# A change to a kernel

A Trainium2 kernel in Tile. Each change is traced through the code before it is run; then its result is given, and at the end why.

## The inputs

From the reference program:

~~~python
kernel_name = 'mk_adj_ffn_d1_adj_256_a23c91'
def setup_inputs(seed: int = 0):
    np.random.seed(seed)
    _w = jnp.asarray
    def _rec_inputs():
        import jax
        import jax.numpy as jnp
        _gk = jax.random.key(seed)
        x = -0.000929 + 1 * jax.random.normal(jax.random.fold_in(_gk, 1), (4096, 256), jnp.float32)
        _w = (1.0 + jnp.arange(4096, dtype=jnp.float32)) ** -0.5
        _w = _w / _w.mean()
        _pij = jnp.clip(0.0078125 * _w[:, None] * _w[None, :], 0.0, 1.0)
        _a = jax.random.uniform(jax.random.fold_in(_gk, 2), (4096, 4096)) < _pij
        adj = _a.astype(jnp.int32)
        return x, adj
    x, adj = _rec_inputs()
    def _L0_gnn_setup():
        import jax, jax.numpy as jnp
        import numpy as np
        N, IN_DIM, OUT_DIM, HEADS = (4096, 256, 256, 4)
        HEAD_DIM = OUT_DIM // HEADS
        NEG_INF = -9000000000000000.0
        LN_EPS = 1e-05
        key = jax.random.key(seed)
        ks = jax.random.split(key, 8)
        x = jax.random.normal(ks[0], (N, IN_DIM), dtype=jnp.float32)
        adj = jax.random.randint(ks[1], (N, N), 0, 2, dtype=jnp.int32)
        W = jax.random.normal(ks[2], (HEADS, IN_DIM, HEAD_DIM), dtype=jnp.float32) * (1.0 / np.sqrt(IN_DIM))
        a1 = jax.random.normal(ks[3], (HEADS, HEAD_DIM), dtype=jnp.float32) * (1.0 / np.sqrt(2 * HEAD_DIM))
        a2 = jax.random.normal(ks[4], (HEADS, HEAD_DIM), dtype=jnp.float32) * (1.0 / np.sqrt(2 * HEAD_DIM))
        Wr = jax.random.normal(ks[5], (IN_DIM, OUT_DIM), dtype=jnp.float32) * (1.0 / np.sqrt(IN_DIM))
        br = jax.random.normal(ks[6], (OUT_DIM,), dtype=jnp.float32) * 0.01
        gamma = jnp.ones((OUT_DIM,), dtype=jnp.float32)
        beta = jnp.zeros((OUT_DIM,), dtype=jnp.float32)
        return {'x': x, 'adj': adj, 'W': W, 'a1': a1, 'a2': a2, 'Wr': Wr, 'br': br, 'gamma': gamma, 'beta': beta}
    _L0_gnn_all = _L0_gnn_setup()
    _L0_gnn_in = {k: v for k, v in _L0_gnn_all.items() if k in ('W', 'a1', 'a2', 'Wr', 'br', 'gamma', 'beta', )}
    del _L0_gnn_all
    def _L0_ffn_setup():
        import jax, jax.numpy as jnp
        import numpy as np
        TOP_K = 2
        key = jax.random.key(seed)
        ks = jax.random.split(key, 4)
        B, L, D, H, E = (8, 4096, 256, 1024, 8)
        s = 0.02
        return {'x': jax.random.normal(ks[0], (B, L, D), jnp.float32), 'Wg': jax.random.normal(ks[1], (D, E), jnp.float32) * s, 'bg': jnp.zeros((E,), jnp.float32), 'W1': jax.random.normal(ks[2], (E, D, H), jnp.float32) * s, 'b1': jnp.zeros((E, H), jnp.float32), 'W2': jax.random.normal(ks[3], (E, H, D), jnp.float32) * s, 'b2': jnp.zeros((E, D), jnp.float32)}
    _L0_ffn_all = _L0_ffn_setup()
    _L0_ffn_in = {k: v for k, v in _L0_ffn_all.items() if k in ('Wg', 'bg', 'W1', 'b1', 'W2', 'b2', )}
    del _L0_ffn_all
    return {
        "x": x,
        "adj": adj,
        "L0_gnn_W": _L0_gnn_in["W"],
        "L0_gnn_a1": _L0_gnn_in["a1"],
        "L0_gnn_a2": _L0_gnn_in["a2"],
        "L0_gnn_Wr": _L0_gnn_in["Wr"],
        "L0_gnn_br": _L0_gnn_in["br"],
        "L0_gnn_gamma": _L0_gnn_in["gamma"],
        "L0_gnn_beta": _L0_gnn_in["beta"],
        "L0_ffn_Wg": _L0_ffn_in["Wg"],
        "L0_ffn_bg": _L0_ffn_in["bg"],
        "L0_ffn_W1": _L0_ffn_in["W1"],
        "L0_ffn_b1": _L0_ffn_in["b1"],
        "L0_ffn_W2": _L0_ffn_in["W2"],
        "L0_ffn_b2": _L0_ffn_in["b2"],
    }
~~~

## The kernel

This version passes the check below. Parts that the changes do not touch are left out, as marked.

~~~python
from contextlib import ExitStack
import concourse.bass as bass
import concourse.tile as tile
from concourse import bass_isa, mybir
from concourse._compat import with_exitstack
from concourse.bass import ts
from concourse.masks import make_identity
F32 = mybir.dt.float32
I32 = mybir.dt.int32
BF16 = mybir.dt.bfloat16
AF = mybir.ActivationFunctionType
OP = mybir.AluOpType
AX = mybir.AxisListType
PSUM = bass.MemoryType.PSUM
P = 128
EPS = 1e-5
SLOPE = 0.2
SPREAD = 40.0
BIG = 1e30
TINY = 1e-27
CH = P
TT = 2 * CH
WT = 3 * CH
LIST = 36 * CH
def over_partitions(vec, n):
    return bass.AP(tensor=vec.tensor, offset=vec.offset, ap=[[0, P], [1, n]])
# ... lines 27 to 46 left out
):
    nc = tc.nc
    N, D = x.shape
    H, _, K = W.shape
    E, _, F = W1.shape
    NT = N // P
    DC = D // P
    FC = F // P
    B = 512
    NB = N // B
    HB = 2
    R = HB * B
    NR = N // R
    EARLY = -(-(2 * (N - R) - E * (TT - 1)) // TT)
    LATE = (2 * N + E * (TT - 1)) // TT - EARLY
    SURE, SURE_WIDE = 14, 2
    KT = -(-N // TT)
    LAG = 6
    W_1, W_2, ID, FIRST, RW = D, D + 1, D + 2, D + 3, D + 4
    TB = B // P
    HK = H * K
    Q = 32
    const = ctx.enter_context(tc.tile_pool(name="const", bufs=1))
    small = ctx.enter_context(tc.tile_pool(name="small", bufs=3))
    ident = const.tile([P, P], F32)
    make_identity(nc, ident)
    made = nc.cur_bb.bb.instructions[-1]
    lists = nc.dram_tensor("lists", [E * LIST, RW], F32, kind="Internal").ap()
    parts = nc.dram_tensor("parts", [H, N], F32, kind="Internal").ap()
    residual = nc.dram_tensor("residual", [N, D], F32, kind="Internal").ap()
    wg = const.tile([P, DC, Q], F32)
    nc.vector.memset(wg, 0.0)
    bgb = const.tile([P, E], F32)
    def numbers(name, shape, pattern, base=0, step=0):
        t = const.tile(shape, F32, name=name)
        with tc.issue_after(made):
            nc.gpsimd.iota(
                t, pattern=pattern, base=base, channel_multiplier=step,
                allow_small_or_imprecise_dtypes=True,
            )
        return t
# ... lines 88 to 92 left out
    before = const.tile([P, P], BF16)
    all1 = const.tile([P, P], BF16)
# ... lines 95 to 99 left out
    token16 = const.tile([P, 2], BF16)
    def made_of_numbers():
        nc.vector.tensor_scalar(before, ahead, 0.0, None, op0=OP.is_gt)
        nc.vector.tensor_copy(token16, token[:, :2])
    others = const.tile([CH, E], F32)
    def rows_of(mat, b):
        return mat[ts(b, B), :].rearrange("(t p) d -> p t d", p=P)
    def rstd_of(var, n, part=1.0):
        v = small.tile([P, n], F32, tag="v", name="v")
        nc.vector.tensor_scalar(v, var, part, EPS, op0=OP.mult, op1=OP.add)
        s = small.tile([P, n], F32, tag="s", name="s")
        nc.scalar.activation(s, v, AF.Sqrt)
        r = small.tile([P, n], F32, tag="r", name="r")
        nc.vector.reciprocal(r, s)
        q = small.tile([P, n], F32, tag="q", name="q")
# ... lines 115 to 119 left out
    def root_of(var, n, part=1.0):
        v = small.tile([P, n], F32, tag="v", name="v")
        nc.vector.tensor_scalar(v, var, part, EPS, op0=OP.mult, op1=OP.add)
        r = small.tile([P, n], F32, tag="r", name="r")
        nc.vector.tensor_scalar(
            r.bitcast(I32), v.bitcast(I32), -0.5, 1597463007.0, op0=OP.mult, op1=OP.add
        )
        q = small.tile([P, n], F32, tag="q", name="q")
        for _ in range(3):
# ... lines 129 to 132 left out
    def moments(src):
        mv = small.tile([P, TB, 2], F32, tag="mv", name="mv")
        for t in range(TB):
            st = small.tile([P, 6], F32, tag="st", name="st")
            nc.vector.bn_stats(st, src[:, t, :])
            nc.vector.bn_aggr(mv[:, t, :], st)
        return mv
    def sums_of(name):
        return small.tile([P, TB], F32, tag=name, name=name)
    def spread(src, total, junk):
        off = sums_of("off")
        nc.vector.tensor_scalar(off, total, -1.0 / D, None, op0=OP.mult)
        square = sums_of("square")
        for t in range(TB):
            nc.scalar.activation(
                junk[:, t, :], src[:, t, :], AF.Square, bias=off[:, t : t + 1],
                accum_out=square[:, t : t + 1],
            )
        return off, square
    moe = ctx.enter_context(tc.tile_pool(name="moe", bufs=1))
    fin = ctx.enter_context(tc.tile_pool(name="fin", bufs=1))
    ps = ctx.enter_context(tc.tile_pool(name="ps", bufs=1, space=PSUM))
    gam = fin.tile([P, D], F32)
    bet = fin.tile([P, D], F32)
    hbar = fin.tile([P, H // 2], F32)
    home = [fin]
    def large(name):
        return home[0].tile([P, TB, D], F32, tag="large", name=name, bufs=3)
    def first_large(name):
        return fin.tile([P, TB, D], F32, tag="first", name=name, bufs=2)
    def loaded(name):
        return fin.tile([P, TB, D], F32, tag="loaded", name=name, bufs=2)
    def residuals(name):
        return fin.tile([P, TB, D], F32, tag="residual", name=name, bufs=1)
    def bank(shape, name):
        return ps.tile(shape, F32, tag="bank", name=name, bufs=3)
    tiny = fin.tile([P, 1], F32)
    nc.vector.memset(tiny, TINY)
    xr0 = moe.tile([CH, 2, RW], F32)
    w10 = moe.tile([P, DC, F], F32)
    b1r = moe.tile([E * FC, P], F32)
    bT = moe.tile([P, FC, E], F32)
    def turn_biases():
        pb = bank([P, E * FC], "pb")
        nc.tensor.transpose(pb, b1r, ident[: E * FC, : E * FC])
        nc.vector.tensor_copy(bT, pb.rearrange("p (e f) -> p f e", e=E))
    plans = [moe]
    def moe_tile(name, shape, dtype=F32):
        return plans[0].tile(shape, dtype, name=name, bufs=1)
    def tables(tag, width):
        return {
# ... lines 184 to 188 left out
            "float": moe_tile(f"float{tag}", [P, 2, width]),
            "int": moe_tile(f"int{tag}", [P, 2, width], I32),
            "past": moe_tile(f"past{tag}", [P, width, E]),
            "parts": 3 if tag == "w" else 2,
            "upto": moe_tile(f"upto{tag}", [P, E]),
        }
    def whole(name, n, least):
        more = moe_tile(f"more{name}", [P, E, KT])
        less = moe_tile(f"less{name}", [P, E])
        nc.vector.tensor_scalar(less, n, least, None, op0=OP.subtract)
        nc.vector.tensor_tensor(
            more, less.unsqueeze(2).to_broadcast([P, E, KT]),
            steps.unsqueeze(1).to_broadcast([P, E, KT]), OP.is_gt,
        )
        tiles = moe_tile(f"tiles{name}", [P, E])
        nc.vector.tensor_reduce(tiles, more, AX.X, OP.add)
        return tiles
    def plan(t, width, n, tiles, used):
# ... lines 207 to 227 left out
        )
        if used is not None:
            nc.vector.tensor_tensor(
                past, own, used.unsqueeze(1).to_broadcast(wide), OP.mult
# ... lines 232 to 247 left out
        return t
    early, rest, broad = tables("e", EARLY), {}, {}
    used = moe_tile("used", [P, E])
    count = moe_tile("count", [P, 3], I32)
    def plan_early():
        n = moe_tile("ne", [P, E])
        nc.vector.tensor_tensor(n, filled, starts, OP.subtract)
        tiles = whole("e", n, TT - 0.5)
        plan(early, EARLY, n, tiles, None)
        nc.vector.tensor_tensor(used, early["upto"], tiles, OP.subtract)
        nc.vector.tensor_scalar(used, used, -1.0, float(EARLY), op0=OP.mult, op1=OP.add)
        nc.vector.tensor_scalar(used, used, 0.0, None, op0=OP.max)
        nc.vector.tensor_tensor(used, used, tiles, OP.min)
    def plan_rest():
        plans[0] = work
        rest.update(tables("r", LATE))
        broad.update(tables("w", E))
        n = moe_tile("nr", [P, E])
# ... lines 266 to 270 left out
        tiles = whole("r", left, 0.0)
# ... lines 272 to 274 left out
        nc.vector.tensor_scalar(full, tiles, 2.0, None, op0=OP.is_ge)
        nc.vector.tensor_tensor(odd, odd, full, OP.mult)
        nc.vector.scalar_tensor_tensor(tiles, odd, -2.0, tiles, op0=OP.mult, op1=OP.add)
        plan(rest, LATE, n, tiles, used)
        nc.vector.tensor_tensor(used, used, tiles, OP.add)
        plan(broad, E, n, odd, used)
        counts = moe_tile("counts", [P, 3])
        nc.vector.tensor_copy(counts[:, 0:1], rest["upto"][:, E - 1 :])
        nc.vector.tensor_copy(counts[:, 1:2], broad["upto"][:, E - 1 :])
        more = moe_tile("more", [P, 2])
        nc.vector.tensor_scalar(more[:, 0:1], counts[:, 0:1], SURE + 0.5, None, op0=OP.is_gt)
        nc.vector.tensor_scalar(
            more[:, 1:2], counts[:, 1:2], SURE_WIDE + 0.5, None, op0=OP.is_gt
        )
        nc.vector.tensor_reduce(counts[:, 2:3], more, AX.X, OP.max)
        nc.vector.tensor_copy(count, counts)
        for t, name in (rest, "r"), (broad, "w"):
            width = t["own"].shape[1]
            spare = moe_tile(f"spare{name}", [CH, width, t["parts"]])
# ... lines 294 to 309 left out
        nc.gpsimd.memset(zeros, 0.0)
        ends = moe_tile("ends", [1, E], I32)
        nc.vector.tensor_copy(ends, filled[0:1, :])
        for e in range(E):
# ... lines 314 to 322 left out
    def after(ins, other, reason):
        tc.add_manual_dep(
            ins, other.name,
            mybir.DependencyInfo(mybir.DependencyClass.Sync, mybir.DependencyReason.DATA),
            reason=reason,
        )
    last = [None]
    def queue(ins):
        if last[0] is not None:
            tc.add_manual_dep(
                ins.ins, last[0],
                mybir.DependencyInfo(
                    mybir.DependencyClass.NoSync, mybir.DependencyReason.DATA
                ),
                reason="the order of the tiles in TensorE",
            )
        last[0] = ins.ins.name
    ordered = [False]
    def order_of(ins):
        if ordered[0]:
            queue(ins)
    why = "the table holds nothing else"
    def entry(t, row, i, top):
        return nc.values_load(
            t["int"][0:1, row, i : i + 1], engines=[mybir.EngineType.SP],
            min_val=0, max_val=top, skip_runtime_bounds_check_because=why,
        )
    def load_rows_of(t, i, xr):
        rows = t["parts"] * CH
        first = entry(t, 1, i, E * LIST - WT)
        ins = nc.sync.dma_start(
            xr, lists[bass.ds(first, rows), :].rearrange("(c p) d -> p c d", p=CH)
        ).ins
        for i in listed:
            after(ins, i, "rows of the tile")
    def load_first(t, i, w1):
        e = entry(t, 0, i, E - 1)
        nc.sync.dma_start(w1, W1[bass.ds(e, 1)].rearrange("o (c p) f -> p (o c) f", p=P))
    with ExitStack() as layer:
        gat = layer.enter_context(tc.tile_pool(name="gat", bufs=1))
        wall = gat.tile([P, DC, HK + 2 * H], F32)
        wr = gat.tile([P, DC, D], F32)
        brm = gat.tile([P, D], F32)
# ... lines 366 to 376 left out
        def rest_of_loads():
            nc.gpsimd.dma_start(wg[:, :, :E], Wg.rearrange("(c p) e -> p c e", p=P))
            nc.gpsimd.dma_start(bgb, over_partitions(bg, E))
            nc.gpsimd.dma_start(gam, over_partitions(gamma, D))
            nc.gpsimd.dma_start(bet, over_partitions(beta, D))
            nc.gpsimd.dma_start(b1r, b1.rearrange("e (c p) -> (e c) p", p=P))
        all1f = gat.tile([P, P], F32)
        nc.vector.memset(all1f, 1.0)
        limit = gat.tile([P, H], F32)
        flag = gat.tile([P, 1], I32)
        def scores_weights():
# ... lines 388 to 396 left out
            sq = gat.tile([P, DC, H], F32)
            nc.vector.tensor_tensor(sq, wall[:, :, HK : HK + H], wall[:, :, HK : HK + H], OP.mult)
            pl = bank([P, H], "plim")
            for c in range(DC):
                nc.tensor.matmul(pl, all1f, sq[:, c, :], start=(c == 0), stop=(c == DC - 1))
            r, v = root_of(pl, H, 1.01 * D)
            nc.vector.tensor_tensor(limit, v, r, OP.mult)
            wide = gat.tile([P, 1], F32)
            nc.vector.tensor_reduce(wide, limit, AX.X, OP.max)
            nc.vector.tensor_scalar(flag, wide, 0.5 * SPREAD, None, op0=OP.is_gt)
        er0 = gat.tile([P, H, R], F32)
        er1 = gat.tile([P, H, R], F32)
        first_masks = er1[:, :2].rearrange("p h r -> p (h r)").bitcast(BF16)
        first_masks = first_masks.rearrange("p (t r) -> p t r", t=TB)
        ha = gat.tile([P, NT, HK], F32)
        unit = gat.tile([P, NT, H, HB + 1], F32)
        nc.gpsimd.memset(unit, 0.0)
        sums = gat.tile([P, DC, NB], F32)
        eb = gat.tile([P, NT, H], F32)
        acc = [
            [
                ps.tile([P, B], F32, tag=f"acc{half}{i}", name=f"acc{half}{i}")
# ... lines 419 to 422 left out
        den = ps.tile([P, B], F32, tag="den")
        nc.vector.memset(den, 0.0)
        turned = {}
        def norm_block(b):
            xb = loaded("xb")
            if b == 0:
                for t in range(TB):
                    nc.sync.dma_start(xb[:, t, :], x[ts(t, P), :])
            else:
                nc.sync.dma_start(xb, rows_of(x, b))
            mv = moments(xb)
            r, _ = root_of(mv[:, :, 1], TB)
            if b == 0:
                off = sums_of("off")
                step.append(nc.vector.scalar_tensor_tensor(
                    off, mv[:, :, 0], -1.0, r, op0=OP.mult, op1=OP.mult
                ).ins)
            pt = [bank([P, B], f"pt{c}") for c in range(DC)]
            for t in range(TB):
                xn = fin.tile([P, D], F32, tag="xn", name="xn", bufs=2)
                if b == 0:
# ... lines 444 to 446 left out
                    )
                else:
                    nc.vector.tensor_scalar(
                        xn, xb[:, t, :], mv[:, t, 0:1], r[:, t : t + 1],
                        op0=OP.subtract, op1=OP.mult,
                    )
                for c in range(DC):
                    nc.tensor.transpose(pt[c][:, ts(t, P)], xn[:, ts(c, P)], ident)
            xT = (first_large if b < 2 else large)("xT")
            xT = xT.rearrange("p t d -> p (t d)").rearrange("p (c i) -> p c i", c=DC)
            for c in range(DC):
# ... lines 458 to 461 left out
        def project_block(b, apart):
            xT = turned[b]
            sc = small.tile([P, TB, 2 * H], F32, tag="sc", name="sc")
# ... lines 465 to 469 left out
            for t in range(TB):
                ph = bank([P, HK + 2 * H], "ph")
                for c in range(DC):
                    nc.tensor.matmul(
                        ph, xT[:, c, ts(t, P)], wall[:, c, :],
                        start=(c == 0), stop=(c == DC - 1),
                    )
                mine = ha[:, b * TB + t, :].rearrange("p (h k) -> p h k", h=H)
                h4 = ph[:, :HK].rearrange("p (h k) -> p h k", h=H)
                if apart:
# ... lines 480 to 487 left out
                    nc.vector.tensor_tensor(
                        mine, h4, ed.unsqueeze(2).to_broadcast([P, H, K]), OP.mult
                    )
                else:
                    nc.vector.tensor_copy(sc[:, t, :], ph[:, HK:])
                    nc.scalar.copy(mine, h4)
                if t % 2 == 0:
                    pr = bank([P, 2, D], "pr")
                for c in range(DC):
                    nc.tensor.matmul(
# ... lines 498 to 506 left out
            part = small.tile([P, H, TB], F32, tag="part", name="part")
            turn = part.rearrange("p h t -> p t h")
            if apart:
                nc.scalar.activation(eb[:, here, :], cols, AF.Exp, scale=1.0 - SLOPE)
                nc.vector.tensor_scalar(turn, rows, 0.0, None, op0=OP.max)
                nc.scalar.activation(part, part, AF.Exp, scale=SLOPE - 1.0)
            else:
                nc.vector.tensor_copy(eb[:, here, :], cols)
                nc.vector.tensor_copy(turn, rows)
            store_parts(b, part, nc.scalar if b == 1 else nc.gpsimd)
        def project_first():
            sc = small.tile([P, TB, 2 * H], F32, tag="sc", name="sc")
# ... lines 519 to 530 left out
            part = small.tile([P, H, TB], F32, tag="part", name="part")
# ... lines 532 to 538 left out
            nc.scalar.activation(eb[:, :TB, :], cols, AF.Exp, scale=1.0 - SLOPE)
            step.append(stored)
            for t in range(TB):
                ins = nc.vector.tensor_tensor(
# ... lines 543 to 545 left out
                ).ins
            step.append(ins)
        def residual_first():
            rb = residuals("rb")
            for t in range(0, TB, 2):
                pr = bank([P, 2, D], "pr")
                for k in range(2):
                    for c in range(DC):
# ... lines 554 to 561 left out
        def store_parts(b, part, queue_of):
            pp = bank([H * TB, P], "pp")
            nc.tensor.transpose(pp, part.rearrange("p h t -> p (h t)"), ident)
            sp = small.tile([H * TB, P], F32, tag="sp", name="sp")
            nc.scalar.copy(sp, pp)
            return queue_of.dma_start(
                parts[:, ts(b, B)].rearrange("h (t p) -> h t p", p=P),
                sp,
            ).ins
        def load_rows(er, b, n, queue_of):
            src = parts[:, b * B : (b + n) * B]
            queue_of.dma_start(
                er,
                bass.AP(
                    tensor=src.tensor, offset=src.offset, ap=[[0, P], [N, H], [1, n * B]]
                ),
            )
        def mean_of_h():
            xm = small.tile([P, DC], F32, tag="xm", name="xm", bufs=1)
            nc.vector.tensor_reduce(xm, sums, AX.X, OP.add)
            nc.vector.tensor_scalar(xm, xm, 1.0 / N, None, op0=OP.mult)
            pm = bank([P, H // 2], "pm")
            for i in range(H // 2):
                for c in range(DC):
                    nc.tensor.matmul(
                        pm[:, i : i + 1], wall[:, c, ts(i, P)], xm[:, c : c + 1],
                        start=(c == 0), stop=(c == DC - 1),
                    )
            nc.vector.tensor_scalar(hbar, pm, TINY, None, op0=OP.mult)
        def load_adj(pool, rows, j, n, bufs):
            at = pool.tile([P, n, len(rows)], I32, tag="adj", name="adj", bufs=bufs)
            nc.sync.dma_start(
                at,
                adjT[j * P : (j + n) * P, rows.start : rows.stop].rearrange(
                    "(t p) i -> p t i", p=P
                ),
            )
            return at
        def sum_rows(w, j, halves):
            for half in halves:
                for h in (1, 0, 3, 2):
                    queue(nc.tensor.matmul(
                        acc[half][h // 2][ts(h % 2, K), :], ha[:, j, ts(h, K)], w[half][h],
                        start=(j == 0), stop=(j == NT - 1),
                    ))
        def sum_weights(w, j, halves):
            for half in halves:
                for h in reversed(range(H)):
                    queue(nc.tensor.matmul(
                        den[h * Q : h * Q + HB, :],
                        unit[:, j, h, 1 - half : 1 - half + HB], w[half][h],
                        start=(j == 0 and half == 0), stop=(j == NT - 1 and half == HB - 1),
                    ))
        def attend(w, j, halves):
            for add in (sum_rows, sum_weights) if j % 2 == 0 else (sum_weights, sum_rows):
                add(w, j, halves)
        def route_block(b, y, total, junk):
            off, square = spread(y, total, junk)
            yield
            r = rstd_of(square, TB, 1.0 / D)
            nc.vector.tensor_tensor(off, off, r, OP.mult)
            xe = fin.tile([P, TB, RW], F32, tag="xe", name="xe", bufs=2)
            for t in range(TB):
# ... lines 625 to 627 left out
                )
            yield
            yield from route_rows(b, xe)
        def route_rows(b, xe):
            xT = large("xT").rearrange("p t d -> p (t d)").rearrange("p (c i) -> p c i", c=DC)
            for c in range(DC):
                pt = bank([P, B], "ptx")
                for t in range(TB):
                    order_of(nc.tensor.transpose(pt[:, ts(t, P)], xe[:, t, ts(c, P)], ident))
                nc.scalar.copy(xT[:, c, :], pt)
            yield
            pl = bank([P, P], "pl")
            for c in range(DC):
                for t in range(TB):
# ... lines 642 to 645 left out
            lT = small.tile([P, P], F32, tag="lT", name="lT", bufs=2)
            nc.scalar.copy(lT, pl)
            if ordered[0]:
                yield
            pg = bank([P, TB, Q], "pg")
            order_of(nc.tensor.transpose(pg.rearrange("p t q -> p (t q)"), lT, ident))
            full = [P, TB, E]
            lg = small.tile(full, F32, tag="lg", name="lg")
# ... lines 654 to 656 left out
            if not ordered[0]:
                yield
            oh = small.tile([P, 2, TB, E], F32, tag="oh", name="oh")
            m = small.tile([P, 2, TB], F32, tag="mm", name="mm")
            for k in range(2):
# ... lines 662 to 667 left out
                f = small.tile([P, TB], F32, tag="first", name="first")
# ... lines 669 to 677 left out
            d = small.tile([P, TB], F32, tag="d", name="d")
            nc.vector.tensor_tensor(d, m[:, 1, :], m[:, 0, :], OP.subtract)
            th = small.tile([P, TB], F32, tag="th", name="th")
            nc.scalar.activation(th, d, AF.Tanh, scale=0.5)
            p1 = small.tile([P, TB], F32, tag="p1", name="p1")
# ... lines 683 to 687 left out
            )
            yield
            on = small.tile([P, TB + 1, E], BF16, tag="on", name="on")
            nc.vector.tensor_tensor(on[:, :TB], oh[:, 0], oh[:, 1], OP.add)
            nc.vector.memset(on[:, TB], 0.0)
            pk = bank([P, TB + 1, E], "pk")
            order_of(nc.tensor.matmul(pk, before, on, start=True, stop=False))
            for t in range(TB):
                order_of(nc.tensor.matmul(
                    pk[:, t + 1 :, :], all1,
                    on[:, t : t + 1, :].to_broadcast([P, TB - t, E]),
                    start=False, stop=(t == TB - 1),
                ))
            rank = small.tile(full, F32, tag="rank", name="rank")
# ... lines 702 to 708 left out
            pos = small.tile([P, 2, TB], F32, tag="pos", name="pos")
            nc.vector.tensor_reduce(pos, oh, AX.X, OP.add)
            at = small.tile([P, 2, TB], I32, tag="at", name="at")
            nc.vector.tensor_copy(at, pos)
            if b == 0:
                missed = small.tile([P, 2, E], F32, tag="missed", name="missed", bufs=1)
# ... lines 715 to 724 left out
                )
                po = bank([CH, E], "po")
                hit = home[0].tile([P, 2, E, CH], BF16, tag="large", name="hit", bufs=3)
                for t in range(2):
# ... lines 729 to 732 left out
                for e in range(E):
                    for t in range(2):
                        nc.tensor.matmul(
                            po[:, e : e + 1], hit[:, t, e, :], token16[:, t : t + 1],
                            start=(t == 0), stop=(t == 1),
                        )
                nc.vector.tensor_copy(others, po)
            for t in range(TB):
                for k in range(2):
# ... lines 742 to 745 left out
                    for i in listed:
                        tc.declare_no_dep(ins, i.name, reason="other places of the lists")
                    listed.append(ins)
        def finish_blocks(a):
            u = fin.tile([P, HB, H // 2, B], F32, tag="u", name="u", bufs=1)
            ud = fin.tile([P, B], F32, tag="ud", name="ud", bufs=1)
            for half in range(HB):
                for i in range(H // 2):
                    nc.scalar.activation(
                        u[:, half, i], acc[half][i], AF.Identity, bias=hbar[:, i : i + 1]
                    )
            nc.scalar.activation(ud, den, AF.Identity, bias=tiny)
            yield
            pd = bank([P, TB, H, Q], "pd")
            for t in range(TB):
                nc.tensor.transpose(
                    pd[:, t].rearrange("p h q -> p (h q)"), ud[:, ts(t, P)], ident
                )
            z = small.tile([P, TB, H, HB], F32, tag="z", name="z")
            nc.vector.reciprocal(z, pd[:, :, :, :HB])
            yield
            for half in range(HB):
                yield from finish_block(a * HB + half, u[:, half], z[:, :, :, half])
        def finish_block(b, u, z):
            xb = loaded("xf")
# ... lines 771 to 775 left out
            for t in range(TB):
                if t % 2 == 0:
                    pt = bank([P, 2, HK], "ptr")
                for i in range(H // 2):
                    nc.tensor.transpose(pt[:, t % 2, ts(i, P)], u[:, i, ts(t, P)], ident)
# ... lines 781 to 785 left out
                if t % 2:
                    yield
            m = large("m")
            nc.scalar.activation(m, y, AF.Relu, scale=-1.0)
            nc.scalar.activation(m, m, AF.Exp, scale=-1.0)
            yield
            nc.vector.scalar_tensor_tensor(y, y, 0.0, m, op0=OP.max, op1=OP.add)
            total = sums_of("total")
# ... lines 794 to 798 left out
            off, square = spread(y, total, m)
            yield
            r = rstd_of(square, TB, 1.0 / D)
            for t in range(TB):
                nc.vector.scalar_tensor_tensor(
                    y[:, t, :], y[:, t, :], off[:, t : t + 1], gam, op0=OP.add, op1=OP.mult
                )
            yield
            total = sums_of("total")
            for t in range(TB):
# ... lines 809 to 812 left out
            nc.gpsimd.dma_start(rows_of(out, b), y)
            yield from route_block(b, y, total, m)
        def loads_of(b, room):
            xb, rb = loaded("xf"), room("rb")
            nc.sync.dma_start(rb, rows_of(residual, b))
            nc.sync.dma_start(xb, rows_of(x, b))
            return xb, rb
        def sums_out():
            u = fin.tile([P, HB, H // 2, B], F32, tag="u", name="u", bufs=1)
            ud = fin.tile([P, B], F32, tag="ud", name="ud", bufs=1)
            for half in range(HB):
                nc.scalar.activation(
                    u[:, half, 0], acc[half][0], AF.Identity, bias=hbar[:, 0:1]
                )
                nc.vector.tensor_scalar(
                    u[:, half, 1], acc[half][1], hbar[:, 1:2], None, op0=OP.add
                )
            nc.scalar.activation(ud, den, AF.Identity, bias=tiny)
            return u, ud
        def turn_sums(ud):
            pd = bank([P, TB, H, Q], "pd")
            for t in range(TB):
                queue(nc.tensor.transpose(
                    pd[:, t].rearrange("p h q -> p (h q)"), ud[:, ts(t, P)], ident
                ))
            z = small.tile([P, TB, H, HB], F32, tag="z", name="z")
            nc.vector.reciprocal(z, pd[:, :, :, :HB])
            return z
        def last_block(b, u, z, given):
            xb, rb = given
            y = large("y")
            for t in range(0, TB, 2):
                pt = bank([P, 2, HK], "ptr")
                for k in range(2):
                    for i in range(H // 2):
# ... lines 848 to 878 left out
            xe = fin.tile([P, TB, RW], F32, tag="xe", name="xe", bufs=2)
# ... lines 880 to 884 left out
            for _ in range(4):
                yield
            yield from route_rows(b, xe)
        def first_tile():
            plan_early()
            load_rows_of(early, 0, xr0)
            load_first(early, 0, w10)
        def fresh():
            last[0] = None
            listed.clear()
        def load_mask(a, j, am=None):
            at = load_adj(gat, range(a * R, (a + 1) * R), j, 1, 3)
            if am is None:
                am = gat.tile([P, R], BF16, tag="am", name="am", bufs=3)
            nc.scalar.activation(am, at[:, 0], AF.Relu)
            nc.scalar.activation(am, am, AF.Sign)
            return am
        warm = gat.tile([P, 1], F32)
# ... lines 903 to 923 left out
        with tc.If(general > 0) as chosen:
            with tc.tile_pool(name="gen", bufs=2) as work:
                home[0] = work
                full = [P, H, B]
                for b in range(NB):
                    if b > 1:
                        norm_block(b)
                    project_block(b, False)
                mean_of_h()
                for b in range(NB):
                    mine = range(b * B, (b + 1) * B)
                    rows, top = er0[:, :, :B], er0[:, :, B:]
                    load_rows(rows, b, 1, nc.scalar)
                    nc.vector.memset(top, -BIG)
                    for j in range(NT):
                        if j % 2 == 0:
                            at = load_adj(work, mine, j, 2, 2)
                        off = work.tile([P, B], F32, tag="off", name="off")
                        nc.vector.tensor_scalar(
# ... lines 943 to 947 left out
                                op0=OP.add, op1=OP.max,
                            )
                    mx = er1[:, :, :B]
                    nc.gpsimd.partition_all_reduce(mx, top, P, bass_isa.ReduceOp.max)
                    nc.vector.tensor_tensor(mx, mx, rows, OP.add)
                    nc.vector.scalar_tensor_tensor(
                        mx, mx, SLOPE, mx, op0=OP.mult, op1=OP.max
                    )
                    for j in range(NT):
                        if j % 2 == 0:
                            at = load_adj(work, mine, j, 2, 2)
                        off = work.tile([P, B], F32, tag="off", name="off")
                        nc.vector.tensor_scalar(
                            off, at[:, j % 2, :], 0.0, -BIG, op0=OP.is_le, op1=OP.mult
                        )
                        w = work.tile(full, F32, tag="w", name="w", bufs=2)
                        for h in range(H):
                            nc.vector.tensor_scalar(
                                w[:, h, :], rows[:, h, :], eb[:, j, h : h + 1], None,
                                op0=OP.add,
                            )
                        nc.vector.scalar_tensor_tensor(
                            w, w, SLOPE, w, op0=OP.mult, op1=OP.max
                        )
                        nc.vector.tensor_tensor(w, w, mx, OP.subtract)
                        nc.vector.tensor_tensor(
                            w, w, off.unsqueeze(1).to_broadcast(full), OP.add
                        )
                        nc.scalar.activation(w, w, AF.Exp)
                        attend({b % HB: [w[:, h, :] for h in range(H)]}, j, [b % HB])
                    if b % HB == HB - 1 and b + 1 < NB:
                        for _ in finish_blocks(b // HB):
                            pass
                turn_biases()
                first_tile()
                home[0] = fin
        fresh()
        with chosen.Else():
            with tc.tile_pool(name="sep", bufs=2) as work:
                def weigh(er, am, j, halves):
                    here = slice(halves[0] * B, (halves[-1] + 1) * B)
                    w = [[] for half in range(HB)]
                    for h in range(H):
                        wh = work.tile([P, R], F32, tag="w", name="w", bufs=10)
                        nc.vector.scalar_tensor_tensor(
                            wh[:, here], er[:, h, here], eb[:, j, h : h + 1], am[:, here],
                            op0=OP.max, op1=OP.mult,
                        )
                        for half in range(HB):
                            w[half].append(wh[:, ts(half, B)])
                    return w
                both = list(range(HB))
                turn_biases()
                ers = [er0, er1]
                er = er0
                pending = None
                for a in range(NR):
                    later = None
                    for j in range(NT):
                        if a == 0 and j % TB == 0 and j // TB + 2 < NB:
                            norm_block(j // TB + 2)
                        if a == 0 and j < TB:
                            am = first_masks[:, j]
                            if j > 1:
                                load_mask(a, j, am)
                            attend(weigh(er, am, j, [0]), j, [0])
                            if j == TB - 1:
                                project_block(1, True)
                                load_rows(er[:, :, B:], 1, 1, nc.sync)
                                for i in range(TB):
                                    attend(weigh(er, first_masks[:, i], i, [1]), i, [1])
                            continue
                        if a == 0 and j % TB == 0 and j // TB + 1 < NB:
                            project_block(j // TB + 1, True)
                        attend(weigh(er, load_mask(a, j), j, both), j, both)
                        if pending and j:
                            next(pending, None)
                            if j % 2 and a + 1 == NR:
                                next(pending, None)
                        if a + 1 == NR and j == 29:
                            first_tile()
                        if j == 20 and a + 1 < NR:
                            later = ers[(a + 1) % 2]
                            load_rows(later, (a + 1) * HB, HB, nc.scalar)
                    if a == 0:
                        mean_of_h()
                    er = later
                    if a + 1 < NR:
                        pending = finish_blocks(a)
                        next(pending)
    work = ctx.enter_context(tc.tile_pool(name="ffn", bufs=2))
    early_rows = [xr0]
    def fetch(t, i):
        nch = t["parts"]
        if t is early:
            xr = early_rows[i]
        else:
            xr = work.tile([CH, t["parts"], RW], F32, tag="xr", name="xr")
            load_rows_of(t, i, xr)
        if t is early and i == 0:
            w1 = w10
        else:
            w1 = work.tile([P, DC, F], F32, tag="w1", name="w1")
            load_first(t, i, w1)
        e = entry(t, 0, i, E - 1)
        w2 = work.tile([P, FC, D], F32, tag="w2", name="w2")
        nc.sync.dma_start(w2, W2[bass.ds(e, 1)].rearrange("o (c p) d -> p (o c) d", p=P))
        b2b = work.tile([CH, D], F32, tag="b2b", name="b2b")
        nc.sync.dma_start(b2b, b2[bass.ds(e, 1)].to_broadcast([CH, D]))
        job = {"t": t, "i": i, "xr": xr, "w1": w1, "w2": w2, "nch": nch, "b2b": b2b}
        job["into"] = out[: N - R] if t is early else out
        return job
    given_out = []
    def prepare(job):
        t, i, xr, nch = job["t"], job["i"], job["xr"], job["nch"]
        spread = [P, FC, E]
        bo = work.tile(spread, F32, tag="bo", name="bo")
        nc.vector.tensor_tensor(
            bo, bT, t["own"][:, i, :].unsqueeze(1).to_broadcast(spread), OP.mult
        )
        bias = work.tile([P, FC], F32, tag="bias", name="bias", bufs=3)
        nc.vector.tensor_reduce(bias, bo, AX.X, OP.add)
        ids = work.tile([CH, nch], I32, tag="ids", name="ids", bufs=EARLY + LAG)
        if t is early:
            nc.vector.tensor_copy(ids, xr[:, :, ID])
        else:
            no = work.tile([CH, nch], F32, tag="no", name="no")
            nc.vector.scalar_tensor_tensor(
                no, inside[:, :nch], t["rows"][:CH, i : i + 1], t["spare"][:, i, :],
                op0=OP.is_ge, op1=OP.mult,
            )
            nc.vector.tensor_tensor(ids, no, xr[:, :, ID], OP.add)
        mark = t["mark"][:CH, i : i + 1]
        one = work.tile([CH, nch], F32, tag="one", name="one")
        nc.vector.scalar_tensor_tensor(
            one, xr[:, :, FIRST], mark, xr[:, :, W_1], op0=OP.is_equal, op1=OP.mult
        )
        share = work.tile([CH, nch], F32, tag="share", name="share", bufs=EARLY + LAG)
        nc.vector.scalar_tensor_tensor(
            share, xr[:, :, FIRST], mark, xr[:, :, W_2], op0=OP.not_equal, op1=OP.mult
        )
        nc.vector.tensor_tensor(share, share, one, OP.add)
        job.update(bias=bias, ids=ids, share=share)
    def turn(job):
        xr, nch = job["xr"], job["nch"]
        if given_out:
            with tc.issue_after(given_out[-1]):
                prepare(job)
        else:
            prepare(job)
        xT = work.tile([P, DC, nch * CH], F32, tag="xT", name="xT")
        for c in range(DC):
            pt = bank([P, nch * CH], "pt")
            for k in range(nch):
                order_of(nc.tensor.transpose(pt[:, ts(k, CH)], xr[:, k, ts(c, P)], ident))
            if c % 2 == 0 or (ordered[0] and given_out):
                nc.scalar.copy(xT[:, c, :], pt)
            else:
                nc.vector.tensor_copy(xT[:, c, :], pt)
        return xT
    turns = [0]
    def up(job, xT):
        nch = job["nch"]
        hT = work.tile([P, FC, nch * CH], F32, tag="hT", name="hT")
        for f in range(FC):
            tag = ("acc00", "acc01", "acc10")[turns[0] % 3]
            ph = ps.tile([P, nch * CH], F32, tag=tag, name="ph")
            turns[0] += 1
            for c in range(DC):
                order_of(nc.tensor.matmul(
                    ph, job["w1"][:, c, ts(f, P)], xT[:, c, :],
                    start=(c == 0), stop=(c == DC - 1),
                ))
            nc.scalar.activation(hT[:, f, :], ph, AF.Gelu, bias=job["bias"][:, f : f + 1])
        return hT
    rounds = [0]
    def down(job, hT):
        w2, ids, share, nch, b2b = (job[k] for k in ("w2", "ids", "share", "nch", "b2b"))
        b2s = []
        for k in range(nch):
            b2s.append(work.tile([CH, D], F32, tag="b2s", name="b2s", bufs=4))
            nc.scalar.activation(b2s[k], b2b, AF.Identity, scale=share[:, k : k + 1])
        for k in range(nch):
            po = ps.tile([CH, D], F32, tag=("acc11", "den")[rounds[0] % 2], name="po")
            rounds[0] += 1
            for f in range(FC):
                order_of(nc.tensor.matmul(
                    po, hT[:, f, ts(k, CH)], w2[:, f, :], start=(f == 0), stop=(f == FC - 1)
                ))
            o = work.tile([CH, D], F32, tag="o", name="o", bufs=2 * LAG)
            given_out.append(nc.vector.scalar_tensor_tensor(
                o, po, share[:, k : k + 1], b2s[k], op0=OP.mult, op1=OP.add
            ).ins)
            nc.gpsimd.indirect_dma_start(
                job["into"], bass.IndirectOffsetOnAxis(ap=ids[:, k : k + 1], axis=0), o, None,
                compute_op=OP.add,
            )
    fresh()
    ordered[0] = True
    u, ud = sums_out()
    b0 = (NR - 1) * HB
    begun = []
    def between(n):
        if n == 0:
            begun.append(turn_sums(ud))
        for half in range(HB):
            if n == 2 * half:
                begun.append(last_block(
                    b0 + half, u[:, half], begun[0][:, :, :, half], given[half],
                ))
            if n >= 2 * half and ordered[0]:
                if next(begun[1 + half], "end") == "end" and half == HB - 1:
                    ordered[0] = False
                    plan_rest()
    todo = [(early, i) for i in range(EARLY)]
    todo += [(broad, i) for i in range(SURE_WIDE)] + [(rest, i) for i in range(SURE)]
    jobs = [fetch(*todo[0])]
    given = []
    for i in range(1, EARLY):
        xr = work.tile([CH, 2, RW], F32, tag="early", name="early", bufs=EARLY - 1)
        load_rows_of(early, i, xr)
        early_rows.append(xr)
        if i in (1, 4):
            jobs.append(fetch(*todo[len(jobs)]))
        if i in (1, 2):
            given.append(loads_of(b0 + i - 1, (residuals, large)[i - 1]))
    job = jobs[0]
    xT = turn(job)
    for i in range(len(todo)):
        if i + 1 == len(jobs) and i + 1 < len(todo):
            jobs.append(fetch(*todo[i + 1]))
        nxt = jobs[i + 1] if i + 1 < len(todo) else None
        hT = up(job, xT)
        between(2 * i)
        if nxt:
            xT = turn(nxt)
        down(job, hT)
        between(2 * i + 1)
        job = nxt
    def held(k, top):
        return nc.values_load(
            count[0:1, k : k + 1], min_val=0, max_val=top,
            skip_runtime_bounds_check_because="no lists make more tiles",
        )
    further = held(2, 1)
    with tc.If(further > 0):
        for k, t, least, top in (0, rest, SURE, LATE), (1, broad, SURE_WIDE, E):
            tiles = held(k, top)
            with ExitStack() as nest:
                for i in range(least, top):
                    nest.enter_context(tc.If(tiles > i))
                    given_out.clear()
                    job = fetch(t, i)
                    down(job, up(job, turn(job)))
_INS = [
    "x", "adj", "L0_gnn_W", "L0_gnn_a1", "L0_gnn_a2", "L0_gnn_Wr", "L0_gnn_br",
    "L0_gnn_gamma", "L0_gnn_beta", "L0_ffn_Wg", "L0_ffn_bg", "L0_ffn_W1", "L0_ffn_b1",
    "L0_ffn_W2", "L0_ffn_b2",
]
def kernel(**inputs):
    import numpy as np
    import concourse.bacc as bacc
    from concourse.bass_utils import run_bass_kernel_spmd
    nc = bacc.Bacc("TRN2", target_bir_lowering=False, num_devices=1)
    arrays, args = {}, []
    for name in _INS:
        a = np.asarray(inputs[name])
        a = np.ascontiguousarray(a.T if name == "adj" else a)
        arrays[f"in_{name}"] = a
        args.append(
            nc.dram_tensor(f"in_{name}", a.shape, mybir.dt.from_np(a.dtype), kind="ExternalInput").ap()
        )
    args.append(nc.dram_tensor("out_0", inputs["x"].shape, F32, kind="ExternalOutput").ap())
    with tile.TileContext(nc) as tc:
        gat_then_moe(tc, *args)
    r = run_bass_kernel_spmd(nc, [arrays], core_ids=[0])
    return r.results[0]["out_0"]
~~~

## The check

Each version is built for the chip and then run in the instruction-level simulator with its race detector on. The run must end, and the outputs must be finite and agree with the reference within bounds. A version can fail by a data race, a semaphore race, a deadlock, NaN or inf, wrong values, a read of memory that it has not written, or a refusal by the build. The simulator fills memory that was never written with NaN and refuses most reads of bytes that still belong to an earlier tile. Tile gives a tile its slot at its first write; tiles of one tag take their slots in the order in which the code first writes them, while other ready work may be reordered; a deadlock over slots is found when the kernel is built.

## Change 1, to the kernel above

~~~diff
--- before.py
+++ after.py
@@ -1055,6 +1055,7 @@
         b2b = work.tile([CH, D], F32, tag="b2b", name="b2b")
         nc.sync.dma_start(b2b, b2[bass.ds(e, 1)].to_broadcast([CH, D]))
         job = {"t": t, "i": i, "xr": xr, "w1": w1, "w2": w2, "nch": nch, "b2b": b2b}
+        job["last"] = t is rest and i == SURE - 1
         job["into"] = out[: N - R] if t is early else out
         return job
     given_out = []
@@ -1067,7 +1068,8 @@
         )
         bias = work.tile([P, FC], F32, tag="bias", name="bias", bufs=3)
         nc.vector.tensor_reduce(bias, bo, AX.X, OP.add)
-        ids = work.tile([CH, nch], I32, tag="ids", name="ids", bufs=EARLY + LAG)
+        bufs, mine = (1, "_last") if job["last"] else (EARLY + LAG, "")
+        ids = work.tile([CH, nch], I32, tag="ids" + mine, name="ids", bufs=bufs)
         if t is early:
             nc.vector.tensor_copy(ids, xr[:, :, ID])
         else:
@@ -1082,7 +1084,7 @@
         nc.vector.scalar_tensor_tensor(
             one, xr[:, :, FIRST], mark, xr[:, :, W_1], op0=OP.is_equal, op1=OP.mult
         )
-        share = work.tile([CH, nch], F32, tag="share", name="share", bufs=EARLY + LAG)
+        share = work.tile([CH, nch], F32, tag="share" + mine, name="share", bufs=bufs)
         nc.vector.scalar_tensor_tensor(
             share, xr[:, :, FIRST], mark, xr[:, :, W_2], op0=OP.not_equal, op1=OP.mult
         )
@@ -1120,20 +1122,26 @@
                 ))
             nc.scalar.activation(hT[:, f, :], ph, AF.Gelu, bias=job["bias"][:, f : f + 1])
         return hT
-    rounds = [0]
+    rounds, optional = [0], [False]
     def down(job, hT):
         w2, ids, share, nch, b2b = (job[k] for k in ("w2", "ids", "share", "nch", "b2b"))
         b2s = []
         for k in range(nch):
-            b2s.append(work.tile([CH, D], F32, tag="b2s", name="b2s", bufs=4))
+            bufs, mine = (2, "_last") if job["last"] else (4, "")
+            b2s.append(work.tile([CH, D], F32, tag="b2s" + mine, name="b2s", bufs=bufs))
             nc.scalar.activation(b2s[k], b2b, AF.Identity, scale=share[:, k : k + 1])
         for k in range(nch):
-            po = ps.tile([CH, D], F32, tag=("acc11", "den")[rounds[0] % 2], name="po")
+            if optional[0]:
+                po = bank([CH, D], "po")
+            else:
+                po = ps.tile([CH, D], F32, tag=("acc11", "den")[rounds[0] % 2], name="po")
             rounds[0] += 1
             for f in range(FC):
                 order_of(nc.tensor.matmul(
                     po, hT[:, f, ts(k, CH)], w2[:, f, :], start=(f == 0), stop=(f == FC - 1)
                 ))
+            if k + 1 == nch:
+                yield
             o = work.tile([CH, D], F32, tag="o", name="o", bufs=2 * LAG)
             given_out.append(nc.vector.scalar_tensor_tensor(
                 o, po, share[:, k : k + 1], b2s[k], op0=OP.mult, op1=OP.add
@@ -1181,7 +1189,10 @@
         between(2 * i)
         if nxt:
             xT = turn(nxt)
-        down(job, hT)
+        giving = down(job, hT)
+        next(giving)
+        if nxt:
+            next(giving, None)
         between(2 * i + 1)
         job = nxt
     def held(k, top):
@@ -1189,6 +1200,7 @@
             count[0:1, k : k + 1], min_val=0, max_val=top,
             skip_runtime_bounds_check_because="no lists make more tiles",
         )
+    optional[0] = True
     further = held(2, 1)
     with tc.If(further > 0):
         for k, t, least, top in (0, rest, SURE, LATE), (1, broad, SURE_WIDE, E):
@@ -1198,7 +1210,9 @@
                     nest.enter_context(tc.If(tiles > i))
                     given_out.clear()
                     job = fetch(t, i)
-                    down(job, up(job, turn(job)))
+                    for _ in down(job, up(job, turn(job))):
+                        pass
+    next(giving, None)
 _INS = [
     "x", "adj", "L0_gnn_W", "L0_gnn_a1", "L0_gnn_a2", "L0_gnn_Wr", "L0_gnn_br",
     "L0_gnn_gamma", "L0_gnn_beta", "L0_ffn_Wg", "L0_ffn_bg", "L0_ffn_W1", "L0_ffn_b1",
~~~

### Trace

1. The diff, hunk by hunk.
- `fetch`: adds `job["last"]`, true only for `(rest, SURE - 1)`. No instruction.
- `prepare`: `ids` (I32) and `share` (F32) of that job move to tags `ids_last` and `share_last`, `bufs=1`, pool `work`.
- `down`: becomes a generator. `b2s` of the last job moves to tag `b2s_last`, `bufs=2`. `po` comes from PSUM tag `bank` (3 slots) when `optional[0]`, else from `acc11`/`den`. A `yield` stands after the matmuls of chunk `nch - 1`.
- Main loop: `next(giving)`, then a second `next` only `if nxt`.
- `optional[0] = True` before the `If`.
- Inside the `If`, `down` is drained by a `for`; after the `If`, `next(giving, None)` emits the tail of the last job.

2. Constants. N=4096, R=1024, TT=256, E=8. EARLY = ceil((6144 − 2040)/256) = ceil(16.03) = 17. LATE = 10232//256 − 17 = 39 − 17 = 22. `todo` has 17 + 2 + 14 = 33 jobs. Index 32 is `(rest, 13)`, so `job["last"]` is true exactly where `nxt` is None. Inside the `If`, `rest` runs i = 14..21 and `broad` i = 2..7, so `last` is false for all of them. Every job goes through `fetch`, so the key always exists.

3. Is every generator finished? Trip 0: the first `next` emits the `b2s` activations, chunk 0 in full and the chunk 1 matmuls. The second `next` emits `o` and the scatter and ends. The order matches the old call. Trip 17 (`broad`, nch=3) yields after chunk 2 and behaves alike. Trip 32 stops at the yield, and the final `next(giving, None)` resumes it, since the `for _ in down(...)` inside the `If` does not rebind `giving`. The locals `po`, `ids`, `share`, `b2s`, `k=1` and `job` belong to the generator frame, so rebinding `job` outside does not reach them. `tables` is partly left out; nch=2 for `rest` follows from `"parts": 3 if tag == "w" else 2`.

4. Which tiles live across the `If`? The tail reads `po` (k=1), `share[:, 1:2]`, `b2s[1]` and `ids[:, 1:2]`. Each is written before the `If`, in `prepare` and the first part of `down`. Does any allocation inside the `If` need one of those slots? Inside, the jobs use tags `ids`, `share` and `b2s`, not the `_last` ones. `b2s_last` has 2 slots for nch=2 tiles, both written once. `ids_last` and `share_last` each hold one tile in one slot. The three SBUF tags see no contention.

5. PSUM slot of the held `po`. `rounds` before job 32 is 17·2 + 2·3 + 13·2 = 66. So k=0 takes `acc11` and k=1 (67) takes `den`. Both are allocated while `optional[0]` is False, because the k=1 allocation precedes the yield. Could the `If` ask for `den`? `up` uses `acc00`, `acc01` and `acc10`; `turn` uses `bank`; `down` now uses `bank`. Nothing touches `den`, so the finished sum (`stop=(f == FC - 1)`) stays until its read. The Trainium skill, "PSUM — Partial Sum Buffer", says a first matmul clears the written-bits only in the bank holding its output, and clears no data. `den` is another bank, and its group is complete.

6. Does `bank` suffice inside the `If`? One job writes pt(c=0), pt(c=1), po(0), po(1) and, for `broad`, po(2). With 3 slots, po(0) takes the third and po(1) reuses the slot of pt(0). That slot's last reader is the copy into `xT`, which precedes `up`. po(2) reuses pt(1) in the same way. The next job's pt(0) needs the slot of po(0), freed by `scalar_tensor_tensor(o, po, ...)` in the earlier job. No cycle forms. `[128, 256]` fp32 is 1 KiB, within a bank, and the tag already holds `[P, B]` tiles of 2 KiB, so PSUM does not grow. VectorE reads one PSUM input there; `share` and `b2s` are in SBUF.

7. Slots of `o`. The last `o` is first written after the `If`, tag `o`, 12 slots. Earlier `o` tiles are freed by their scatters, which need `ids` and `o` written earlier. Nothing inside the `If` depends on the tail, so the request can be met whether the branch is taken or skipped.

8. `w2`, `hT`, `b2b`, `xr` and `w1` of job 32: do any have readers in the tail? `hT` and `w2` are read by the matmuls before the yield. `b2b` is read by the activations at the top of `down`. `xr` is read in `turn`. All have their last reader before the `If`, so the 2-slot tags rotate as before.

9. Manual ordering. `given_out` is cleared in the `If`, and the tail appends one entry that nobody reads. `order_of` acts only while `ordered[0]`, which `between` sets False when the second `last_block` ends; it must have done so for `rest` to be planned before job 19. The tail has no TensorE instruction. `between(65)` now runs before the tail and does nothing once `ordered[0]` is False. `turn(nxt)` for job 32 runs in trip 31, with the same `given_out[-1]` as before.

10. The scatter-add into `out`. The tail's `indirect_dma_start(..., compute_op=OP.add)` now follows the optional scatters. The Trainium skill, "DMA: Bandwidth & Descriptors", warns that an accumulating DMA beside another access of the same bytes loses writes unless the earlier one is waited for. All these scatters name the same destination `out`, and no `declare_no_dep` is attached to them in `down`, so Tile tracks them as write after write. The `If` is also scheduled as a unit that outside instructions do not interleave with. A token receives two expert contributions, so swapping their order changes only fp32 rounding.

11. Space. New bytes per partition: `b2s_last` 2 × 1 KiB, plus `ids_last` and `share_last` at 8 bytes each before padding. That is about 2 KiB more in pool `ffn`, which opens after `gat` is closed. The total cannot be formed, because `tables`, `plan` and `plan_rest` are partly left out. The freed `gat` pool held `er0`, `er1` and `ha` (16 + 16 + 32 KiB), while `ffn` holds `w1`, `w2` and `hT` at 16 + 16 + 24 KiB and more. The margin is therefore unknown.

12. Weighing. No fault is certain on the printed lines. Two open risks remain, both at build time: the 2 KiB of growth, and tiles written before the `If` and read after it. The riskiest new access is the tail's read of `po` in `den`. It is closed by `if optional[0]: po = bank([CH, D], "po")`, which keeps the `If` off that bank, while the `_last` tags do the same for SBUF. The forecast is a pass.

Verdict before the run: it passes the check (chance of passing: 82 in 100).

### Result

The version passed the check. It also gave the right result on a Trainium2 chip.

## Why change 1 passed

A near version deadlocked:

~~~text
DeadlockException: Deadlock detected!
Tile b2s_18908 (needed by I-18827, BassTileConditionalBlock from kernel.py::1202) is waiting for a slot of tag 'b2s' (without tag= or offset=, a tile's tag is its name) of pool 'ffn' (bufs=4); only 1 of that tag's slots is held (by b2s_18795), but this control-flow block can't start until as many are free as its body uses.
If the tiles on a line above must be live at the same time, raise bufs= for their tag or give some of them another tag.
  line 1232, in kernel: with tile.TileContext(nc) as tc:
~~~

From that version to this one:

~~~diff
--- before.py
+++ after.py
@@ -1056,4 +1056,5 @@
         nc.sync.dma_start(b2b, b2[bass.ds(e, 1)].to_broadcast([CH, D]))
         job = {"t": t, "i": i, "xr": xr, "w1": w1, "w2": w2, "nch": nch, "b2b": b2b}
+        job["last"] = t is rest and i == SURE - 1
         job["into"] = out[: N - R] if t is early else out
         return job
@@ -1068,5 +1069,6 @@
         bias = work.tile([P, FC], F32, tag="bias", name="bias", bufs=3)
         nc.vector.tensor_reduce(bias, bo, AX.X, OP.add)
-        ids = work.tile([CH, nch], I32, tag="ids", name="ids", bufs=EARLY + LAG)
+        bufs, mine = (1, "_last") if job["last"] else (EARLY + LAG, "")
+        ids = work.tile([CH, nch], I32, tag="ids" + mine, name="ids", bufs=bufs)
         if t is early:
             nc.vector.tensor_copy(ids, xr[:, :, ID])
@@ -1083,5 +1085,5 @@
             one, xr[:, :, FIRST], mark, xr[:, :, W_1], op0=OP.is_equal, op1=OP.mult
         )
-        share = work.tile([CH, nch], F32, tag="share", name="share", bufs=EARLY + LAG)
+        share = work.tile([CH, nch], F32, tag="share" + mine, name="share", bufs=bufs)
         nc.vector.scalar_tensor_tensor(
             share, xr[:, :, FIRST], mark, xr[:, :, W_2], op0=OP.not_equal, op1=OP.mult
@@ -1126,5 +1128,6 @@
         b2s = []
         for k in range(nch):
-            b2s.append(work.tile([CH, D], F32, tag="b2s", name="b2s", bufs=4))
+            bufs, mine = (2, "_last") if job["last"] else (4, "")
+            b2s.append(work.tile([CH, D], F32, tag="b2s" + mine, name="b2s", bufs=bufs))
             nc.scalar.activation(b2s[k], b2b, AF.Identity, scale=share[:, k : k + 1])
         for k in range(nch):
~~~

The risk is the tail of the last job, emitted by `next(giving, None)` after `with tc.If(further > 0):`. It reads `po`, `share[:, k : k + 1]`, `b2s[k]` and `ids[:, k : k + 1]` for k = 1, all written before the block, so their slots stay held while the block runs.

The deciding rule comes from the message: a control-flow block cannot start until as many slots of a tag are free as its body uses. In the near version `b2s` has `bufs=4`, and the message names b2s_18795 as the one holder of a slot. The only `b2s` tile with a reader after the block is `b2s[1]` of job `(rest, 13)`, which keeps its slot until then. The body allocates 8 × 2 + 6 × 3 = 34 `b2s` tiles, so it uses all 4 slots and only 3 are free. The build stops, and no program reaches a chip.

`tag="b2s" + mine` with `bufs=2` moves the held tile to `b2s_last`, which the body never names. The same `mine` suffix takes the held `ids` and `share` off the shared tags; a version lacking only those is not run. `if optional[0]: po = bank([CH, D], "po")` keeps the body off `den`, where the held `po` sits. In the first kernel `down` finished before the `If`, so none of these tiles was held.

The trace in hindsight. The forecast was right. Step 4 decided it: it listed the four tiles read after the `If` and found that the body allocates none of the `_last` tags. Step 5 did the same for `den` (round 67). One sentence of step 6 holds only after a `broad` job: by the step's own rotation over 3 slots, a `rest` job writes four `bank` tiles, so the next job's pt(0) takes the slot of pt(1), not of po(0). The conclusion that no cycle forms stands. The trace did not state the rule in the message, that one held slot blocks a block whose body uses every slot of the tag. Step 3 inferred nch=2 with `tables` partly left out, and step 9 inferred the end of `ordered[0]` with `last_block` partly left out. Step 11 left the space margin open; the pass settles that the added 2 KiB fits and that tiles held across the `If` build.

To carry over. When a change moves a tile's last read from before a `tc.If` to after it, list every tile held across the block and check that the body does not need that slot: where the held tile is one that the body itself does not use, like `b2s[1]` in the near version, the block starts only when as many slots of the tag are free as its body uses.
